# A change to a kernel

A Trainium2 kernel in Tile for eight cores. Each change is traced through the code before it is run; then its result is given, and at the end why.

## The kernel

This version passes the check below.

~~~python
import numpy as np
import ml_dtypes
import concourse.bass as bass
from concourse import mybir
F32 = mybir.dt.float32
BF16 = mybir.dt.bfloat16
F16 = mybir.dt.float16
ALU = mybir.AluOpType
ACTF = mybir.ActivationFunctionType
AX = mybir.AxisListType
HALF = 374
KT = 125
TT = 126
H = 8
D = 64
def input_shard_spec():
    return {}
def _consts():
    a = np.zeros((128, 256), np.float32)
    for col in range(256):
        j = col if col < 127 else col - 1
        if col == 127:
            a[127, col] = -1.0
            continue
        rights = 0
        while j > 0:
            parent = (j - 1) // 2
            right = j == 2 * parent + 2
            a[parent, col] = 1.0 if right else -1.0
            rights += int(right)
            j = parent
        a[127, col] = -float(rights)
    sel = np.zeros((128, 4, 8), np.float32)
    for two in range(2):
        for p in range(4):
            sel[64 * two:64 * two + 64, p, 2 * p + two] = 1.0
    return np.concatenate([np.eye(128, dtype=np.float32), a, sel.reshape(128, 32)], 1).astype(ml_dtypes.bfloat16)
def kernel(tc, ins, outs):
    nc = tc.nc
    V, S, G, T, SP = nc.vector, nc.scalar, nc.gpsimd, nc.tensor, nc.sync
    out = outs[0]
    const_d = nc.inline_tensor(_consts(), name="const_c")
    pid = nc.partition_id()
    c7 = pid // 7
    b = pid // 2
    def sv(v, lo, hi):
        return v.with_bounds(min_val=lo, max_val=hi)
    row_q = sv(b * 249 + (b // 3) * 3, 0, 750)
    row_k = sv((pid * HALF + 2992) // 3 + (pid // 4) * 2 + 2, 999, 1874)
    row_v = sv((pid * HALF + 5984) // 3 + ((pid + 6) // 8) * 2 + 4 - c7, 1998, 2872)
    row_o = sv(pid * HALF + b * 2, 0, 2624)
    q_off = sv(2 - b % 3, 0, 2)
    k_off = sv(2 - (pid * 2 + 1) % 3, 0, 2)
    v_off = sv(4 - (pid * 2 + 2) % 3 - c7 * 3, 0, 4)
    d_off = sv((pid % 2) * HALF + 2, 2, 376)
    x = ins["x"][:, :, :].rearrange("b n c -> (b n) c")
    def two_blocks(name, width):
        ap = ins[name][:]
        return bass.AP(ap.tensor, ap.offset, [[width, 128], [127 * width, 2], [1, width]])
    with (
        tc.sbuf_pool(name="w", bufs=1) as W,
        tc.sbuf_pool(name="work", bufs=2) as K,
        tc.psum_pool(name="big", bufs=3) as PB,
        tc.psum_pool(name="small", bufs=2) as PS,
    ):
        const = W.tile([128, 416], BF16, name="const")
        ident = const[:, 0:128]
        tree = const[:, 128:384]
        xq = W.tile([128, 2, 128], BF16, name="xq")
        xk = W.tile([128, 128], BF16, name="xk")
        xv = W.tile([128, 128], BF16, name="xv")
        xo = W.tile([128, 384], BF16, name="xo")
        kern = W.tile([128, 3, D], BF16, name="kern")
        wq = W.tile([65, 1536], BF16, name="wq")
        bn = W.tile([128, 4, D], BF16, name="bn")
        b0 = W.tile([128, D], BF16, name="b0")
        w0 = W.tile([128, 4, 2, D], BF16, name="w0")
        w1 = W.tile([128, 2, 65], BF16, name="w1")
        w2 = W.tile([128, 2, 4096], BF16, name="w2")
        b2 = W.tile([128, 2, D], BF16, name="b2")
        S.dma_start(out=const[:], in_=const_d[:, :])
        S.dma_start(out=kern[:], in_=ins["L0_tok_kernel"].rearrange("k c o -> c k o"))
        S.dma_start(out=bn[:, 0, :], in_=ins["L0_tok_moving_var"][None, :].to_broadcast([128, D]))
        SP.dma_start(out=xq[:126, :, :], in_=x[bass.ds(row_q, 252), :].rearrange("(g p) c -> p g c", p=126))
        SP.dma_start(out=xk[:, :], in_=x[bass.ds(row_k, 128), :])
        for i, n in ((1, "L0_tok_bias"), (2, "L0_tok_moving_mean"), (3, "L0_tok_beta")):
            S.dma_start(out=bn[:, i, :], in_=ins[n][None, :].to_broadcast([128, D]))
        G.dma_start(out=wq[:64, :], in_=ins["L0_attn_Wqkv"][:, :])
        G.dma_start(out=wq[64:65, :], in_=ins["L0_attn_bqkv"][None, :])
        SP.dma_start(out=xv[:, :], in_=x[bass.ds(row_v, 128), :])
        G.memset(xo[96:128, 128:384], 0.0)
        SP.dma_start(out=xo[0:125, :], in_=x[bass.ds(row_o, 375), :].rearrange("(p c) n -> p (c n)", c=3))
        SP.dma_start(out=xo[125:126, 0:128], in_=x[bass.ds(row_o + 375, 1), :])
        G.memset(w0[0:64, :, 1, :], 0.0)
        G.memset(w0[64:128, :, 0, :], 0.0)
        w0v = ins["L0_attn_W0"].rearrange("(d p two) o -> two d p o", p=4, two=2)
        for two in range(2):
            SP.dma_start(out=w0[64 * two:64 * two + 64, :, two, :], in_=w0v[two])
        SP.dma_start(out=b0[:], in_=ins["L0_attn_b0"][None, :].to_broadcast([128, D]))
        SP.dma_start(out=w1[:, :, 0:64], in_=two_blocks("L0_ffn_w1s", 64))
        SP.dma_start(out=w1[:, :, 64:65], in_=two_blocks("L0_ffn_b1s", 1))
        SP.dma_start(out=b2[:], in_=two_blocks("L0_ffn_b2s", 64))
        w2f = ins["L0_ffn_w2s"].rearrange("n d o -> n (d o)")
        for part in range(2):
            for blk in range(2):
                SP.dma_start(out=w2[:, blk, 2048 * part:2048 * part + 2048], in_=w2f[127 * blk:127 * blk + 128, 2048 * part:2048 * part + 2048])
        S.preload_act_table(ACTF.Sqrt)
        eps = W.tile([128, 2], F32, name="eps")
        G.memset(eps[:, 0:1], 1e-3)
        G.memset(eps[:, 1:2], 1e-5)
        mhalf = W.tile([128, 1], F32, name="mhalf")
        G.memset(mhalf[:], -0.5)
        lnT = W.tile([65, 4, 128], F16, name="lnT")
        G.memset(lnT[64:65, :, :], 1.0)
        z2T = [W.tile([65, n, KT], F16, name=f"z2T{n}") for n in (2, 1)]
        for t in z2T:
            G.memset(t[64:65, :, :], 1.0)
        qT = W.tile([128, 4, 768], F16, name="qT")
        G.memset(qT[:, :, 744:768], 0.0)
        kT = W.tile([128, 4, 384], F16, name="kT")
        vT = W.tile([128, 4, 384], F16, name="vT")
        G.memset(vT[:, :, 372:384], 0.0)
        xsO = W.tile([128, 3, TT], BF16, name="xsO")
        mine = W.tile([128, 3, D], BF16, name="mine")
        G.memset(mine[96:128, :, :], 0.0)
        ident16 = W.tile([128, 128], F16, name="ident16")
        G.tensor_copy(ident16[:], ident)
        sel = W.tile([128, 4, 8], F32, name="sel")
        G.tensor_copy(sel[:], const[:, 384:416].rearrange("q (p h) -> q p h", p=4))
        ident8 = W.tile([8, 8], F32, name="ident8")
        G.tensor_copy(ident8[:], const[0:8, 0:8])
        ks = W.tile([128, 3, D], BF16, name="ks")
        V.tensor_scalar(ks[:], kern[:], 0.0, 0.5, ALU.is_ge, ALU.subtract)
        inv4 = W.tile([128, D], F32, name="inv4")
        shift = W.tile([128, D], F32, name="shift")
        shift_b0 = W.tile([128, D], F32, name="shift_b0")
        std = W.tile([128, D], F32, name="std")
        S.activation(std[:], bn[:, 0, :], ACTF.Sqrt, bias=eps[:, 0:1])
        V.reciprocal(std[:], std[:])
        V.tensor_scalar(inv4[:], std[:], 4.0, None, ALU.mult)
        G.tensor_tensor(shift[:], bn[:, 1, :], bn[:, 2, :], ALU.subtract)
        G.tensor_tensor(shift[:], shift[:], std[:], ALU.mult)
        G.tensor_tensor(shift[:], shift[:], bn[:, 3, :], ALU.add)
        xsA = W.tile([128, 508], BF16, name="xsA")
        tp = PB.tile([128, 508], BF16, name="tp", tag="b")
        T.transpose(tp[:, 0:126], xq[:126, 0, :], ident[:126, :126])
        T.transpose(tp[:, 126:252], xq[:126, 1, :], ident[:126, :126])
        V.tensor_scalar(xsA[:, 0:252], tp[:, 0:252], 0.0, 0.5, ALU.is_ge, ALU.subtract)
        tp2 = PB.tile([128, 256], BF16, name="tp2", tag="b")
        T.transpose(tp2[:, 0:128], xk[:, :], ident)
        T.transpose(tp2[:, 128:256], xv[:, :], ident)
        V.tensor_scalar(xsA[:, 252:508], tp2[:], 0.0, 0.5, ALU.is_ge, ALU.subtract)
        starts = (0, 125, 252, 380)
        cv = PB.tile([128, 4, D], F32, name="cv", tag="b")
        for i in range(4):
            for k in range(3):
                T.matmul(cv[:TT, i, :], lhsT=xsA[:, starts[i] + k:starts[i] + k + TT], rhs=ks[:, k, :], start=k == 0, stop=k == 2)
        hA = W.tile([128, 4, D], F32, name="hA")
        ln = W.tile([128, 4, D], F16, name="ln")
        st = W.tile([128, 4, 6], F32, name="st")
        mv = W.tile([128, 4, 2], F32, name="mv")
        rs = W.tile([128, 4], F32, name="rs")
        nmr = W.tile([128, 4], F32, name="nmr")
        V.tensor_tensor(hA[:TT], cv[:TT], inv4[:TT, None, :].to_broadcast([TT, 4, D]), ALU.mult)
        V.tensor_tensor(hA[:TT], hA[:TT], shift[:TT, None, :].to_broadcast([TT, 4, D]), ALU.add)
        for i in range(4):
            V.bn_stats(st[:TT, i, :], hA[:TT, i, :])
        for i in range(4):
            V.bn_aggr(mv[:TT, i, :], st[:TT, i, :])
        S.activation(rs[:TT], mv[:TT, :, 1], ACTF.Sqrt, bias=eps[:TT, 1:2])
        V.reciprocal(rs[:TT], rs[:TT])
        S.preload_act_table(ACTF.Exp)
        V.scalar_tensor_tensor(nmr[:TT], mv[:TT, :, 0], -1.0, rs[:TT], ALU.mult, ALU.mult)
        for i in range(4):
            if i % 2 == 0:
                V.tensor_scalar(ln[:TT, i, :], hA[:TT, i, :], mv[:TT, i, 0:1], rs[:TT, i:i + 1], ALU.subtract, ALU.mult)
            else:
                S.activation(ln[:TT, i, :], hA[:TT, i, :], ACTF.Identity, bias=nmr[:TT, i:i + 1], scale=rs[:TT, i:i + 1])
        lp = PB.tile([64, 4, 128], F16, name="lp", tag="b")
        for i in (0, 1, 2, 3):
            T.transpose(lp[:, i, :TT], ln[:TT, i, :], ident16[:TT, :TT])
        V.tensor_copy(lnT[:64, :, :TT], lp[:, :, :TT])
        wr = W.tile([65, 3, 512], BF16, name="wr")
        for c in range(3):
            dst = wr[:, c, :].rearrange("j (h d) -> j d h", h=8)
            src = wq[:, c * 512:c * 512 + 512].rearrange("j (d h) -> j d h", h=8)
            if c == 0:
                G.tensor_copy(dst, src)
            else:
                S.copy(dst, src)
        def interleaved(t, p, off, n):
            return t[:, p, bass.ds(off, 3 * n)].rearrange("p (t c) -> p c t", c=3)
        def qk_proj(p):
            qp = PB.tile([128, 2, 512], F32, name="qp", tag="b")
            for c in range(3):
                T.matmul(qp[:, c // 2, (c % 2) * 250:(c % 2) * 250 + 250], lhsT=wr[:, c, 128 * p:128 * p + 128], rhs=lnT[:, 0:2, :125], start=True, stop=True)
            kp = PS.tile([128, 3, TT], F32, name="kp", tag="s")
            for c in range(3):
                T.matmul(kp[:, c, :], lhsT=wr[:, c, 128 * p:128 * p + 128], rhs=lnT[:, 2, :TT], start=True, stop=True)
            qdst = interleaved(qT, p, q_off, 250)
            V.tensor_scalar(qdst[:, 0:2, :], qp[:, 0, 0:500].rearrange("p (c t) -> p c t", c=2), 0.125, None, ALU.mult)
            S.mul(qdst[:, 2, :], qp[:, 1, 0:250], 0.125)
            S.copy(interleaved(kT, p, k_off, TT), kp[:])
        def v_proj(p):
            vp = PS.tile([128, 3, TT], F32, name="vp", tag="s")
            for c in range(3):
                T.matmul(vp[:, c, :], lhsT=wr[:, c, 128 * p:128 * p + 128], rhs=lnT[:, 3, :TT], start=True, stop=True)
            S.copy(interleaved(vT, p, v_off, TT), vp[:])
        hb = W.tile([128, 3, D], F32, name="hb")
        def own_tokens():
            G.tensor_tensor(shift_b0[:], shift[:], b0[:], ALU.add)
            op = PS.tile([128, 3, 128], BF16, name="op", tag="s")
            for c in range(3):
                T.transpose(op[:, c, :TT], xo[:TT, 128 * c:128 * c + 128], ident[:TT, :TT])
            V.tensor_scalar(xsO[:], op[:, :, :TT], 0.0, 0.5, ALU.is_ge, ALU.subtract)
            oc = PS.tile([128, 3, D], F32, name="oc", tag="s")
            for c in range(3):
                for k in range(3):
                    m, cc = (c + k) // 3, (c + k) % 3
                    T.matmul(oc[:KT, c, :], lhsT=xsO[:, cc, m:m + KT], rhs=ks[:, k, :], start=k == 0, stop=k == 2)
            V.tensor_tensor(hb[:KT], oc[:KT], inv4[:KT, None, :].to_broadcast([KT, 3, D]), ALU.mult)
            G.tensor_tensor(hb[:KT], hb[:KT], shift_b0[:KT, None, :].to_broadcast([KT, 3, D]), ALU.add)
        w1T = W.tile([65, 2, 128], BF16, name="w1T")
        def tree_weights():
            wp = PS.tile([65, 2, 128], BF16, name="wp", tag="s")
            for blk in range(2):
                T.transpose(wp[:, blk, :], w1[:, blk, :], ident)
            S.copy(w1T[:], wp[:])
            G.memset(w1T[:64, 0, 127:128], 0.0)
            G.memset(w1T[64:65, 0, 127:128], 1.0)
        Gt = [W.tile([128, H, D], F16, name=f"G{c}") for c in range(3)]
        nm = [W.tile([128, H], F32, name=f"nm{c}") for c in range(3)]
        sm = [W.tile([128, H], F32, name=f"sm{c}") for c in range(3)]
        dg = [W.tile([128, H], F32, name=f"dg{c}") for c in range(3)]
        def g_tile(c):
            gp = PS.tile([128, 512], F32, name="gp", tag="s")
            for p in range(4):
                T.matmul(gp[:KT, 128 * p:128 * p + 128], lhsT=vT[:, p, 4 + c:4 + c + 373:3], rhs=w0[:, p, :, :].rearrange("q t o -> q (t o)"), start=True, stop=True)
            S.copy(Gt[c][:KT].rearrange("p h o -> p (h o)"), gp[:KT, :])
        def attn_pair(c, p):
            sps = [PB.tile([128, 2, 512], F32, name="sp", tag="b") for _ in range(2)]
            for s in range(2):
                for two in range(2):
                    p0 = 64 * two
                    T.matmul(sps[two][:KT, s, :374], lhsT=kT[p0:p0 + 64, p, 2 + c:2 + c + 373:3], rhs=qT[p0:p0 + 64, p, 2 + 374 * s:376 + 374 * s], start=True, stop=True)
            for two in range(2):
                h = 2 * p + two
                V.tensor_reduce(nm[c][:KT, h:h + 1], sps[two][:KT, :, :374], axis=AX.XY, op=ALU.max, negate=True)
                junk = K.tile([128, 2, 374], BF16, name="junk")
                S.activation(junk[:KT], sps[two][:KT, :, :374], ACTF.Exp, bias=nm[c][:KT, h:h + 1], accum_out=sm[c][:KT, h:h + 1])
        def diag(c):
            prod = K.tile([128, 4, KT], F32, name="prod")
            qd = qT[:, :, bass.ds(d_off + c, 375)].rearrange("p h (t c) -> p h t c", c=3)[:, :, :, 0]
            G.tensor_tensor(prod[:], kT[:, :, 2 + c:2 + c + 373:3], qd, ALU.mult)
            dp = PS.tile([8, 128], F32, name="dp", tag="s")
            for p in range(4):
                T.matmul(dp[:, :KT], lhsT=sel[:, p, :], rhs=prod[:, p, :], start=p == 0, stop=p == 3)
            dT = K.tile([8, 128], F32, name="dT")
            S.copy(dT[:, :KT], dp[:, :KT])
            dq = PS.tile([128, H], F32, name="dq", tag="s")
            T.transpose(dq[:KT, :], dT[:, :KT], ident8[:])
            S.copy(dg[c][:KT], dq[:KT, :])
        aw = [W.tile([128, H], F32, name=f"aw{c}") for c in range(3)]
        h2 = [W.tile([128, D], F32, name=f"h2_{c}") for c in range(3)]
        z2 = [W.tile([128, D], F16, name=f"z2_{c}") for c in range(3)]
        def weigh(c, lo, hi):
            e = K.tile([128, H], F32, name="e")
            r = K.tile([128, H], F32, name="r")
            V.tensor_tensor(e[:KT, lo:hi], dg[c][:KT, lo:hi], nm[c][:KT, lo:hi], ALU.add)
            S.activation(e[:KT, lo:hi], e[:KT, lo:hi], ACTF.Exp)
            V.reciprocal(r[:KT, lo:hi], sm[c][:KT, lo:hi])
            V.tensor_tensor(aw[c][:KT, lo:hi], e[:KT, lo:hi], r[:KT, lo:hi], ALU.mult)
        def mix_pe(c):
            hp = PS.tile([128, D], F32, name="hp", tag="s")
            for h in range(H):
                dm = K.tile([128, KT], F16, name="dm")
                G.tensor_scalar(dm[:KT, :], ident16[:KT, :KT], aw[c][:KT, h:h + 1], None, ALU.mult)
                T.matmul(hp[:KT, :], lhsT=dm[:KT, :], rhs=Gt[c][:KT, h, :], start=h == 0, stop=h == H - 1)
            V.tensor_tensor(h2[c][:KT], hp[:KT, :], hb[:KT, c, :], ALU.add)
        def mix_dve(c, lo, hi):
            for h in range(lo, hi):
                V.scalar_tensor_tensor(h2[c][:KT], Gt[c][:KT, h, :], aw[c][:KT, h:h + 1], hb[:KT, c, :] if h == 0 else h2[c][:KT], ALU.mult, ALU.add)
        def norm2(c, zt):
            st2 = K.tile([128, 6], F32, name="st2")
            mv2 = K.tile([128, 2], F32, name="mv2")
            rs2 = K.tile([128, 1], F32, name="rs2")
            V.bn_stats(st2[:KT], h2[c][:KT])
            V.bn_aggr(mv2[:KT], st2[:KT])
            V.tensor_scalar(rs2[:KT], mv2[:KT, 1:2], 1e-5, None, ALU.add)
            G.tensor_tensor(rs2[:KT], rs2[:KT], mhalf[:KT], ALU.pow)
            V.tensor_scalar(z2[c][:KT], h2[c][:KT], mv2[:KT, 0:1], rs2[:KT], ALU.subtract, ALU.mult)
            zp = PS.tile([64, 128], F16, name="zp", tag="s")
            T.transpose(zp[:, :KT], z2[c][:KT, :], ident16[:KT, :KT])
            V.tensor_copy(zt, zp[:, :KT])
        def paths(n, zt):
            lg = PS.tile([128, 2, n], F32, name="lg", tag="s")
            for blk in range(2):
                T.matmul(lg[:, blk, :], lhsT=w1T[:, blk, :], rhs=zt, start=True, stop=True)
            g = K.tile([128, n], BF16, name=f"g{n}")
            V.tensor_scalar(g[:], lg[:, 0, :], 0.0, None, ALU.is_gt)
            al = K.tile([128, 2, n], F32, name=f"al{n}")
            S.activation(al[:], lg[:], ACTF.Abs)
            S.activation(al[:], al[:], ACTF.Gelu)
            cp = PS.tile([128, 2, n], F32, name="cp", tag="s")
            for blk in range(2):
                T.matmul(cp[:, blk, :], lhsT=tree[:, 128 * blk:128 * blk + 128], rhs=g[:], start=True, stop=True)
            pw = W.tile([128, 2, n], BF16, name=f"pw{n}")
            V.scalar_tensor_tensor(pw[:], cp[:], -0.5, al[:], ALU.is_ge, ALU.mult)
            return pw
        def leaf(c, pw, col, by_act):
            acc = PS.tile([128, D], F32, name="acc", tag="s")
            for blk in range(2):
                T.matmul(acc[:KT, :], lhsT=pw[:, blk, col:col + KT], rhs=b2[:, blk, :], start=blk == 0, stop=False)
            for q in range(4):
                we = PB.tile([128, 2, 512], F32, name="we", tag="b")
                for s in range(2):
                    for blk in range(2):
                        T.matmul(we[:KT, s, :], lhsT=pw[:, blk, col:col + KT], rhs=w2[:, blk, 1024 * q + 512 * s:1024 * q + 512 * s + 512], start=blk == 0, stop=blk == 1)
                for s in range(2):
                    zz = K.tile([128, 8, D], BF16, name="zz", bufs=4)
                    src = we[:KT, s, :].rearrange("p (d o) -> p d o", d=8)
                    d0 = 16 * q + 8 * s
                    xb = z2[c][:KT, d0:d0 + 8, None].to_broadcast([KT, 8, D])
                    if 2 * q + s in by_act:
                        ev = K.tile([128, 8, D], BF16, name="ev", bufs=3)
                        S.copy(ev[:KT], src)
                        G.tensor_tensor(zz[:KT], ev[:KT], xb, ALU.mult)
                    else:
                        V.tensor_tensor(zz[:KT], src, xb, ALU.mult)
                    for dd in range(8):
                        T.matmul(acc[:KT, :], lhsT=ident[:KT, :KT], rhs=zz[:KT, dd, :], start=False, stop=q == 3 and s == 1 and dd == 7)
            V.tensor_tensor(mine[:KT, c, :], acc[:KT, :], h2[c][:KT], ALU.add)
        of = out[:, :, :].rearrange("b n o -> (b n) o")
        every = W.tile([128, 8, 3 * D], BF16, name="every")
        grp = [list(range(8))]
        for p in range(4):
            qk_proj(p)
            attn_pair(0, p)
            if p == 1:
                own_tokens()
            if p == 2:
                tree_weights()
        for p in range(4):
            v_proj(p)
        diag(0)
        g_tile(0)
        for p in range(4):
            attn_pair(1, p)
            if p == 0:
                weigh(0, 0, 8)
                mix_pe(0)
                norm2(0, z2T[0][:64, 0, :])
        diag(1)
        g_tile(1)
        diag(2)
        g_tile(2)
        for p in range(4):
            attn_pair(2, p)
            if p == 0:
                weigh(1, 0, 8)
                mix_pe(1)
                norm2(1, z2T[0][:64, 1, :])
            if p == 2:
                weigh(2, 0, 4)
                mix_dve(2, 0, 4)
        weigh(2, 4, 8)
        mix_dve(2, 4, 8)
        norm2(2, z2T[1][:64, 0, :])
        pwa = paths(2 * KT, z2T[0][:, :, :].rearrange("p a b -> p (a b)"))
        pwb = paths(KT, z2T[1][:, 0, :])
        leaf(0, pwa, 0, (1, 4, 7))
        leaf(1, pwa, KT, (1, 4, 7))
        leaf(2, pwb, 0, (1, 4))
        with tc.collective(replica_groups=grp, shared_outs=[every[:]], sems=1) as cc:
            (recv,) = cc.sems
            cc.remote_dma_broadcast_einops(every[:], mine[:].rearrange("p c o -> p (c o)"), remote_sem=recv, repeat="R p f -> S p R f")
            cc.wait_inc(recv, 16, acquire=[every[:]])
        main = of.rearrange("(r n) o -> r n o", r=8)
        SP.dma_start(out=main[:, 0:372, :].rearrange("r (p c) o -> p r (c o)", c=3), in_=every[0:124, :, :])
        S.dma_start(out=main[:, 372:374, :].rearrange("r (p c) o -> p r (c o)", c=2), in_=every[124:125, :, 0:128])
~~~

## The check

Each version is built for the chip and then run in the instruction-level simulator with its race detector on. The run must end, and the outputs must be finite and agree with the reference within bounds. A version can fail by a data race, a semaphore race, a deadlock, NaN or inf, wrong values, a read of memory that it has not written, or a refusal by the build. The simulator fills memory that was never written with NaN and refuses most reads of bytes that still belong to an earlier tile. Tile gives a tile its slot at its first write; tiles of one tag take their slots in the order in which the code first writes them, while other ready work may be reordered; a deadlock over slots is found when the kernel is built.

## Change 1, to the kernel above

~~~diff
--- before.py
+++ after.py
@@ -40,19 +40,6 @@
     V, S, G, T, SP = nc.vector, nc.scalar, nc.gpsimd, nc.tensor, nc.sync
     out = outs[0]
     const_d = nc.inline_tensor(_consts(), name="const_c")
-    pid = nc.partition_id()
-    c7 = pid // 7
-    b = pid // 2
-    def sv(v, lo, hi):
-        return v.with_bounds(min_val=lo, max_val=hi)
-    row_q = sv(b * 249 + (b // 3) * 3, 0, 750)
-    row_k = sv((pid * HALF + 2992) // 3 + (pid // 4) * 2 + 2, 999, 1874)
-    row_v = sv((pid * HALF + 5984) // 3 + ((pid + 6) // 8) * 2 + 4 - c7, 1998, 2872)
-    row_o = sv(pid * HALF + b * 2, 0, 2624)
-    q_off = sv(2 - b % 3, 0, 2)
-    k_off = sv(2 - (pid * 2 + 1) % 3, 0, 2)
-    v_off = sv(4 - (pid * 2 + 2) % 3 - c7 * 3, 0, 4)
-    d_off = sv((pid % 2) * HALF + 2, 2, 376)
     x = ins["x"][:, :, :].rearrange("b n c -> (b n) c")
     def two_blocks(name, width):
         ap = ins[name][:]
@@ -78,21 +65,37 @@
         w1 = W.tile([128, 2, 65], BF16, name="w1")
         w2 = W.tile([128, 2, 4096], BF16, name="w2")
         b2 = W.tile([128, 2, D], BF16, name="b2")
-        S.dma_start(out=const[:], in_=const_d[:, :])
-        S.dma_start(out=kern[:], in_=ins["L0_tok_kernel"].rearrange("k c o -> c k o"))
-        S.dma_start(out=bn[:, 0, :], in_=ins["L0_tok_moving_var"][None, :].to_broadcast([128, D]))
+        S.preload_act_table_set("natural_log_exp_and_others")
+        SP.dma_start(out=bn[:, 0, :], in_=ins["L0_tok_moving_var"][None, :].to_broadcast([128, D]))
+        SP.dma_start(out=wq[:64, :], in_=ins["L0_attn_Wqkv"][:, :])
+        SP.dma_start(out=kern[:], in_=ins["L0_tok_kernel"].rearrange("k c o -> c k o"))
+        G.dma_start(out=const[:], in_=const_d[:, :])
+        V.memset(xo[96:128, 128:384], 0.0)
+        eps = W.tile([128, 3], F32, name="eps")
+        V.memset(eps[:, 0:1], 1e-3)
+        V.memset(eps[:, 1:2], 1e-5)
+        V.memset(eps[:, 2:3], float(np.log(4.0)))
+        for i, n in ((1, "L0_tok_bias"), (2, "L0_tok_moving_mean"), (3, "L0_tok_beta")):
+            G.dma_start(out=bn[:, i, :], in_=ins[n][None, :].to_broadcast([128, D]))
+        G.dma_start(out=wq[64:65, :], in_=ins["L0_attn_bqkv"][None, :])
+        pid = nc.partition_id()
+        c7 = pid // 7
+        b = pid // 2
+        def sv(v, lo, hi):
+            return v.with_bounds(min_val=lo, max_val=hi)
+        row_q = sv(b * 249 + (b // 3) * 3, 0, 750)
+        row_k = sv((pid * HALF + 2992) // 3 + (pid // 4) * 2 + 2, 999, 1874)
+        row_v = sv((pid * HALF + 5984) // 3 + ((pid + 6) // 8) * 2 + 4 - c7, 1998, 2872)
+        row_o = sv(pid * HALF + b * 2, 0, 2624)
+        q_off = sv(2 - b % 3, 0, 2)
+        k_off = sv(2 - (pid * 2 + 1) % 3, 0, 2)
+        v_off = sv(4 - (pid * 2 + 2) % 3 - c7 * 3, 0, 4)
+        d_off = sv((pid % 2) * HALF + 2, 2, 376)
         SP.dma_start(out=xq[:126, :, :], in_=x[bass.ds(row_q, 252), :].rearrange("(g p) c -> p g c", p=126))
         SP.dma_start(out=xk[:, :], in_=x[bass.ds(row_k, 128), :])
-        for i, n in ((1, "L0_tok_bias"), (2, "L0_tok_moving_mean"), (3, "L0_tok_beta")):
-            S.dma_start(out=bn[:, i, :], in_=ins[n][None, :].to_broadcast([128, D]))
-        G.dma_start(out=wq[:64, :], in_=ins["L0_attn_Wqkv"][:, :])
-        G.dma_start(out=wq[64:65, :], in_=ins["L0_attn_bqkv"][None, :])
         SP.dma_start(out=xv[:, :], in_=x[bass.ds(row_v, 128), :])
-        G.memset(xo[96:128, 128:384], 0.0)
         SP.dma_start(out=xo[0:125, :], in_=x[bass.ds(row_o, 375), :].rearrange("(p c) n -> p (c n)", c=3))
         SP.dma_start(out=xo[125:126, 0:128], in_=x[bass.ds(row_o + 375, 1), :])
-        G.memset(w0[0:64, :, 1, :], 0.0)
-        G.memset(w0[64:128, :, 0, :], 0.0)
         w0v = ins["L0_attn_W0"].rearrange("(d p two) o -> two d p o", p=4, two=2)
         for two in range(2):
             SP.dma_start(out=w0[64 * two:64 * two + 64, :, two, :], in_=w0v[two])
@@ -104,90 +107,93 @@
         for part in range(2):
             for blk in range(2):
                 SP.dma_start(out=w2[:, blk, 2048 * part:2048 * part + 2048], in_=w2f[127 * blk:127 * blk + 128, 2048 * part:2048 * part + 2048])
-        S.preload_act_table(ACTF.Sqrt)
-        eps = W.tile([128, 2], F32, name="eps")
-        G.memset(eps[:, 0:1], 1e-3)
-        G.memset(eps[:, 1:2], 1e-5)
-        mhalf = W.tile([128, 1], F32, name="mhalf")
-        G.memset(mhalf[:], -0.5)
-        lnT = W.tile([65, 4, 128], F16, name="lnT")
-        G.memset(lnT[64:65, :, :], 1.0)
-        z2T = [W.tile([65, n, KT], F16, name=f"z2T{n}") for n in (2, 1)]
-        for t in z2T:
-            G.memset(t[64:65, :, :], 1.0)
-        qT = W.tile([128, 4, 768], F16, name="qT")
-        G.memset(qT[:, :, 744:768], 0.0)
-        kT = W.tile([128, 4, 384], F16, name="kT")
-        vT = W.tile([128, 4, 384], F16, name="vT")
-        G.memset(vT[:, :, 372:384], 0.0)
-        xsO = W.tile([128, 3, TT], BF16, name="xsO")
-        mine = W.tile([128, 3, D], BF16, name="mine")
-        G.memset(mine[96:128, :, :], 0.0)
-        ident16 = W.tile([128, 128], F16, name="ident16")
-        G.tensor_copy(ident16[:], ident)
-        sel = W.tile([128, 4, 8], F32, name="sel")
-        G.tensor_copy(sel[:], const[:, 384:416].rearrange("q (p h) -> q p h", p=4))
-        ident8 = W.tile([8, 8], F32, name="ident8")
-        G.tensor_copy(ident8[:], const[0:8, 0:8])
-        ks = W.tile([128, 3, D], BF16, name="ks")
-        V.tensor_scalar(ks[:], kern[:], 0.0, 0.5, ALU.is_ge, ALU.subtract)
         inv4 = W.tile([128, D], F32, name="inv4")
         shift = W.tile([128, D], F32, name="shift")
-        shift_b0 = W.tile([128, D], F32, name="shift_b0")
-        std = W.tile([128, D], F32, name="std")
-        S.activation(std[:], bn[:, 0, :], ACTF.Sqrt, bias=eps[:, 0:1])
-        V.reciprocal(std[:], std[:])
-        V.tensor_scalar(inv4[:], std[:], 4.0, None, ALU.mult)
+        S.activation(inv4[:], bn[:, 0, :], ACTF.Ln, bias=eps[:, 0:1])
+        S.activation(inv4[:], inv4[:], ACTF.Exp, bias=eps[:, 2:3], scale=-0.5)
+        ks = W.tile([128, 3, D], BF16, name="ks")
+        ksi = W.tile([128, 3, D], F16, name="ksi")
+        V.tensor_scalar(ks[:], kern[:], 0.0, 0.5, ALU.is_ge, ALU.subtract)
+        V.tensor_tensor(ksi[:], ks[:], inv4[:, None, :].to_broadcast([128, 3, D]), ALU.mult)
         G.tensor_tensor(shift[:], bn[:, 1, :], bn[:, 2, :], ALU.subtract)
-        G.tensor_tensor(shift[:], shift[:], std[:], ALU.mult)
+        G.tensor_tensor(shift[:], shift[:], inv4[:], ALU.mult)
+        G.tensor_scalar(shift[:], shift[:], 0.25, None, ALU.mult)
         G.tensor_tensor(shift[:], shift[:], bn[:, 3, :], ALU.add)
-        xsA = W.tile([128, 508], BF16, name="xsA")
-        tp = PB.tile([128, 508], BF16, name="tp", tag="b")
-        T.transpose(tp[:, 0:126], xq[:126, 0, :], ident[:126, :126])
-        T.transpose(tp[:, 126:252], xq[:126, 1, :], ident[:126, :126])
-        V.tensor_scalar(xsA[:, 0:252], tp[:, 0:252], 0.0, 0.5, ALU.is_ge, ALU.subtract)
-        tp2 = PB.tile([128, 256], BF16, name="tp2", tag="b")
-        T.transpose(tp2[:, 0:128], xk[:, :], ident)
-        T.transpose(tp2[:, 128:256], xv[:, :], ident)
-        V.tensor_scalar(xsA[:, 252:508], tp2[:], 0.0, 0.5, ALU.is_ge, ALU.subtract)
-        starts = (0, 125, 252, 380)
-        cv = PB.tile([128, 4, D], F32, name="cv", tag="b")
-        for i in range(4):
-            for k in range(3):
-                T.matmul(cv[:TT, i, :], lhsT=xsA[:, starts[i] + k:starts[i] + k + TT], rhs=ks[:, k, :], start=k == 0, stop=k == 2)
-        hA = W.tile([128, 4, D], F32, name="hA")
+        lnT = W.tile([65, 4, 128], F16, name="lnT")
+        ones = W.tile([1, 128], F32, name="ones")
+        V.memset(ones[:], 1.0)
+        V.memset(lnT[64:65, :, :], 1.0)
+        ident16 = W.tile([128, 128], F16, name="ident16")
+        V.tensor_copy(ident16[:], ident)
+        wr = W.tile([65, 3, 512], BF16, name="wr")
+        for c in range(3):
+            dst = wr[:, c, :].rearrange("j (h d) -> j d h", h=8)
+            src = wq[:, c * 512:c * 512 + 512].rearrange("j (d h) -> j d h", h=8)
+            if c == 0:
+                V.tensor_copy(dst, src)
+            else:
+                S.copy(dst, src)
+        xsA = W.tile([128, 512], BF16, name="xsA")
+        V.memset(xsA[:, 252:256], 0.5)
         ln = W.tile([128, 4, D], F16, name="ln")
         st = W.tile([128, 4, 6], F32, name="st")
         mv = W.tile([128, 4, 2], F32, name="mv")
         rs = W.tile([128, 4], F32, name="rs")
         nmr = W.tile([128, 4], F32, name="nmr")
-        V.tensor_tensor(hA[:TT], cv[:TT], inv4[:TT, None, :].to_broadcast([TT, 4, D]), ALU.mult)
-        V.tensor_tensor(hA[:TT], hA[:TT], shift[:TT, None, :].to_broadcast([TT, 4, D]), ALU.add)
-        for i in range(4):
-            V.bn_stats(st[:TT, i, :], hA[:TT, i, :])
-        for i in range(4):
-            V.bn_aggr(mv[:TT, i, :], st[:TT, i, :])
-        S.activation(rs[:TT], mv[:TT, :, 1], ACTF.Sqrt, bias=eps[:TT, 1:2])
-        V.reciprocal(rs[:TT], rs[:TT])
-        S.preload_act_table(ACTF.Exp)
-        V.scalar_tensor_tensor(nmr[:TT], mv[:TT, :, 0], -1.0, rs[:TT], ALU.mult, ALU.mult)
-        for i in range(4):
-            if i % 2 == 0:
-                V.tensor_scalar(ln[:TT, i, :], hA[:TT, i, :], mv[:TT, i, 0:1], rs[:TT, i:i + 1], ALU.subtract, ALU.mult)
-            else:
-                S.activation(ln[:TT, i, :], hA[:TT, i, :], ACTF.Identity, bias=nmr[:TT, i:i + 1], scale=rs[:TT, i:i + 1])
-        lp = PB.tile([64, 4, 128], F16, name="lp", tag="b")
-        for i in (0, 1, 2, 3):
-            T.transpose(lp[:, i, :TT], ln[:TT, i, :], ident16[:TT, :TT])
-        V.tensor_copy(lnT[:64, :, :TT], lp[:, :, :TT])
-        wr = W.tile([65, 3, 512], BF16, name="wr")
-        for c in range(3):
-            dst = wr[:, c, :].rearrange("j (h d) -> j d h", h=8)
-            src = wq[:, c * 512:c * 512 + 512].rearrange("j (d h) -> j d h", h=8)
-            if c == 0:
-                G.tensor_copy(dst, src)
-            else:
-                S.copy(dst, src)
+        def tokens(srcs, col, groups, cvs, pool, tag):
+            tp = pool.tile([128, 256], BF16, name="tp", tag=tag)
+            at = 0
+            for s in srcs:
+                n = s.shape[0]
+                T.transpose(tp[:, at:at + n], s, ident[:n, :n])
+                at += n
+            V.tensor_scalar(xsA[:, col:col + at], tp[:, 0:at], 0.0, 0.5, ALU.is_ge, ALU.subtract)
+            for i, first in groups:
+                for k in range(3):
+                    T.matmul(cvs[:TT, i, :], lhsT=xsA[:, first + k:first + k + TT], rhs=ksi[:, k, :], start=k == 0, stop=False)
+                T.matmul(cvs[:TT, i, :], lhsT=ones[:, :TT], rhs=shift[0:1, :], start=False, stop=True)
+        def normalize(lo, hi, cvs):
+            for i in range(lo, hi):
+                V.bn_stats(st[:TT, i, :], cvs[:TT, i, :])
+            for i in range(lo, hi):
+                V.bn_aggr(mv[:TT, i, :], st[:TT, i, :])
+            S.activation(rs[:TT, lo:hi], mv[:TT, lo:hi, 1], ACTF.Ln, bias=eps[:TT, 1:2])
+            S.activation(rs[:TT, lo:hi], rs[:TT, lo:hi], ACTF.Exp, scale=-0.5)
+            V.scalar_tensor_tensor(nmr[:TT, lo:hi], mv[:TT, lo:hi, 0], -1.0, rs[:TT, lo:hi], ALU.mult, ALU.mult)
+            for i in range(lo, hi):
+                if i % 2 == 0:
+                    V.tensor_scalar(ln[:TT, i, :], cvs[:TT, i, :], mv[:TT, i, 0:1], rs[:TT, i:i + 1], ALU.subtract, ALU.mult)
+                else:
+                    S.activation(ln[:TT, i, :], cvs[:TT, i, :], ACTF.Identity, bias=nmr[:TT, i:i + 1], scale=rs[:TT, i:i + 1])
+            lp = PS.tile([64, 4, 128], F16, name="lp", tag="s")
+            for i in range(lo, hi):
+                T.transpose(lp[:, i, :TT], ln[:TT, i, :], ident16[:TT, :TT])
+            V.tensor_copy(lnT[:64, lo:hi, :TT], lp[:, lo:hi, :TT])
+        cv = PB.tile([128, 4, D], F32, name="cv", tag="b")
+        tokens([xq[:126, 0, :], xq[:126, 1, :]], 0, ((0, 0), (1, 125)), cv, PS, "s")
+        tokens([xk[:, :]], 256, ((2, 256),), cv, PS, "s")
+        normalize(0, 3, cv)
+        tokens([xv[:, :]], 384, ((3, 384),), cv, PS, "s")
+        normalize(3, 4, cv)
+        z2T = [W.tile([65, n, KT], F16, name=f"z2T{n}") for n in (2, 1)]
+        for t in z2T:
+            G.memset(t[64:65, :, :], 1.0)
+        qT = W.tile([128, 4, 768], F16, name="qT")
+        kT = W.tile([128, 4, 384], F16, name="kT")
+        vT = W.tile([128, 4, 384], F16, name="vT")
+        G.memset(qT[:, :, 744:768], 0.0)
+        G.memset(vT[:, :, 372:384], 0.0)
+        G.memset(w0[0:64, :, 1, :], 0.0)
+        G.memset(w0[64:128, :, 0, :], 0.0)
+        mhalf = W.tile([128, 1], F32, name="mhalf")
+        G.memset(mhalf[:], -0.5)
+        sel = W.tile([128, 4, 8], F32, name="sel")
+        G.tensor_copy(sel[:], const[:, 384:416].rearrange("q (p h) -> q p h", p=4))
+        shift_b0 = W.tile([128, D], F32, name="shift_b0")
+        G.tensor_tensor(shift_b0[:], shift[:], b0[:], ALU.add)
+        xsO = W.tile([128, 3, TT], BF16, name="xsO")
+        mine = W.tile([128, 3, D], BF16, name="mine")
+        G.memset(mine[96:128, :, :], 0.0)
         def interleaved(t, p, off, n):
             return t[:, p, bass.ds(off, 3 * n)].rearrange("p (t c) -> p c t", c=3)
         def qk_proj(p):
@@ -199,16 +205,18 @@
                 T.matmul(kp[:, c, :], lhsT=wr[:, c, 128 * p:128 * p + 128], rhs=lnT[:, 2, :TT], start=True, stop=True)
             qdst = interleaved(qT, p, q_off, 250)
             V.tensor_scalar(qdst[:, 0:2, :], qp[:, 0, 0:500].rearrange("p (c t) -> p c t", c=2), 0.125, None, ALU.mult)
+            S.copy(interleaved(kT, p, k_off, TT), kp[:])
             S.mul(qdst[:, 2, :], qp[:, 1, 0:250], 0.125)
-            S.copy(interleaved(kT, p, k_off, TT), kp[:])
         def v_proj(p):
             vp = PS.tile([128, 3, TT], F32, name="vp", tag="s")
             for c in range(3):
                 T.matmul(vp[:, c, :], lhsT=wr[:, c, 128 * p:128 * p + 128], rhs=lnT[:, 3, :TT], start=True, stop=True)
-            S.copy(interleaved(vT, p, v_off, TT), vp[:])
+            if p % 2 == 0:
+                V.tensor_copy(interleaved(vT, p, v_off, TT), vp[:])
+            else:
+                S.copy(interleaved(vT, p, v_off, TT), vp[:])
         hb = W.tile([128, 3, D], F32, name="hb")
         def own_tokens():
-            G.tensor_tensor(shift_b0[:], shift[:], b0[:], ALU.add)
             op = PS.tile([128, 3, 128], BF16, name="op", tag="s")
             for c in range(3):
                 T.transpose(op[:, c, :TT], xo[:TT, 128 * c:128 * c + 128], ident[:TT, :TT])
@@ -225,69 +233,69 @@
             wp = PS.tile([65, 2, 128], BF16, name="wp", tag="s")
             for blk in range(2):
                 T.transpose(wp[:, blk, :], w1[:, blk, :], ident)
-            S.copy(w1T[:], wp[:])
+            V.tensor_copy(w1T[:], wp[:])
             G.memset(w1T[:64, 0, 127:128], 0.0)
             G.memset(w1T[64:65, 0, 127:128], 1.0)
         Gt = [W.tile([128, H, D], F16, name=f"G{c}") for c in range(3)]
         nm = [W.tile([128, H], F32, name=f"nm{c}") for c in range(3)]
         sm = [W.tile([128, H], F32, name=f"sm{c}") for c in range(3)]
-        dg = [W.tile([128, H], F32, name=f"dg{c}") for c in range(3)]
+        dg = W.tile([128, 3, H], F32, name="dg")
         def g_tile(c):
             gp = PS.tile([128, 512], F32, name="gp", tag="s")
             for p in range(4):
                 T.matmul(gp[:KT, 128 * p:128 * p + 128], lhsT=vT[:, p, 4 + c:4 + c + 373:3], rhs=w0[:, p, :, :].rearrange("q t o -> q (t o)"), start=True, stop=True)
-            S.copy(Gt[c][:KT].rearrange("p h o -> p (h o)"), gp[:KT, :])
-        def attn_pair(c, p):
-            sps = [PB.tile([128, 2, 512], F32, name="sp", tag="b") for _ in range(2)]
+            if c == 0:
+                S.copy(Gt[c][:KT].rearrange("p h o -> p (h o)"), gp[:KT, :])
+            else:
+                V.tensor_copy(Gt[c][:KT].rearrange("p h o -> p (h o)"), gp[:KT, :])
+        def attn(c, h):
+            p, p0 = h // 2, 64 * (h % 2)
+            sp = PB.tile([128, 2, 512], F32, name="sp", tag="b")
             for s in range(2):
-                for two in range(2):
-                    p0 = 64 * two
-                    T.matmul(sps[two][:KT, s, :374], lhsT=kT[p0:p0 + 64, p, 2 + c:2 + c + 373:3], rhs=qT[p0:p0 + 64, p, 2 + 374 * s:376 + 374 * s], start=True, stop=True)
-            for two in range(2):
-                h = 2 * p + two
-                V.tensor_reduce(nm[c][:KT, h:h + 1], sps[two][:KT, :, :374], axis=AX.XY, op=ALU.max, negate=True)
-                junk = K.tile([128, 2, 374], BF16, name="junk")
-                S.activation(junk[:KT], sps[two][:KT, :, :374], ACTF.Exp, bias=nm[c][:KT, h:h + 1], accum_out=sm[c][:KT, h:h + 1])
-        def diag(c):
-            prod = K.tile([128, 4, KT], F32, name="prod")
-            qd = qT[:, :, bass.ds(d_off + c, 375)].rearrange("p h (t c) -> p h t c", c=3)[:, :, :, 0]
-            G.tensor_tensor(prod[:], kT[:, :, 2 + c:2 + c + 373:3], qd, ALU.mult)
-            dp = PS.tile([8, 128], F32, name="dp", tag="s")
-            for p in range(4):
-                T.matmul(dp[:, :KT], lhsT=sel[:, p, :], rhs=prod[:, p, :], start=p == 0, stop=p == 3)
-            dT = K.tile([8, 128], F32, name="dT")
-            S.copy(dT[:, :KT], dp[:, :KT])
-            dq = PS.tile([128, H], F32, name="dq", tag="s")
-            T.transpose(dq[:KT, :], dT[:, :KT], ident8[:])
-            S.copy(dg[c][:KT], dq[:KT, :])
+                T.matmul(sp[:KT, s, :374], lhsT=kT[p0:p0 + 64, p, 2 + c:2 + c + 373:3], rhs=qT[p0:p0 + 64, p, 2 + 374 * s:376 + 374 * s], start=True, stop=True)
+            V.tensor_reduce(nm[c][:KT, h:h + 1], sp[:KT, :, :374], axis=AX.XY, op=ALU.max, negate=True)
+            junk = K.tile([128, 2, 374], BF16, name="junk")
+            S.activation(junk[:KT], sp[:KT, :, :374], ACTF.Exp, bias=nm[c][:KT, h:h + 1], accum_out=sm[c][:KT, h:h + 1])
+        def diag():
+            dq = PS.tile([128, 3, H], F32, name="dq", tag="s")
+            for c in range(3):
+                prod = K.tile([128, 4, KT], F32, name="prod", bufs=3)
+                qd = qT[:, :, bass.ds(d_off + c, 375)].rearrange("p h (t c) -> p h t c", c=3)[:, :, :, 0]
+                G.tensor_tensor(prod[:], kT[:, :, 2 + c:2 + c + 373:3], qd, ALU.mult)
+                for p in range(4):
+                    T.matmul(dq[:KT, c, :], lhsT=prod[:, p, :], rhs=sel[:, p, :], start=p == 0, stop=p == 3)
+            V.tensor_copy(dg[:KT], dq[:KT])
         aw = [W.tile([128, H], F32, name=f"aw{c}") for c in range(3)]
         h2 = [W.tile([128, D], F32, name=f"h2_{c}") for c in range(3)]
         z2 = [W.tile([128, D], F16, name=f"z2_{c}") for c in range(3)]
         def weigh(c, lo, hi):
             e = K.tile([128, H], F32, name="e")
             r = K.tile([128, H], F32, name="r")
-            V.tensor_tensor(e[:KT, lo:hi], dg[c][:KT, lo:hi], nm[c][:KT, lo:hi], ALU.add)
+            V.tensor_tensor(e[:KT, lo:hi], dg[:KT, c, lo:hi], nm[c][:KT, lo:hi], ALU.add)
             S.activation(e[:KT, lo:hi], e[:KT, lo:hi], ACTF.Exp)
             V.reciprocal(r[:KT, lo:hi], sm[c][:KT, lo:hi])
             V.tensor_tensor(aw[c][:KT, lo:hi], e[:KT, lo:hi], r[:KT, lo:hi], ALU.mult)
-        def mix_pe(c):
+        def mix(c, parts):
             hp = PS.tile([128, D], F32, name="hp", tag="s")
-            for h in range(H):
-                dm = K.tile([128, KT], F16, name="dm")
-                G.tensor_scalar(dm[:KT, :], ident16[:KT, :KT], aw[c][:KT, h:h + 1], None, ALU.mult)
-                T.matmul(hp[:KT, :], lhsT=dm[:KT, :], rhs=Gt[c][:KT, h, :], start=h == 0, stop=h == H - 1)
+            for eng, lo, hi in parts:
+                weigh(c, lo, hi)
+                gm = K.tile([128, H, D], F16, name="gm")
+                eng.tensor_tensor(gm[:KT, lo:hi, :], Gt[c][:KT, lo:hi, :], aw[c][:KT, lo:hi, None].to_broadcast([KT, hi - lo, D]), ALU.mult)
+                for h in range(lo, hi):
+                    T.matmul(hp[:KT, :], lhsT=ident16[:KT, :KT], rhs=gm[:KT, h, :], start=h == 0, stop=h == H - 1)
             V.tensor_tensor(h2[c][:KT], hp[:KT, :], hb[:KT, c, :], ALU.add)
-        def mix_dve(c, lo, hi):
-            for h in range(lo, hi):
-                V.scalar_tensor_tensor(h2[c][:KT], Gt[c][:KT, h, :], aw[c][:KT, h:h + 1], hb[:KT, c, :] if h == 0 else h2[c][:KT], ALU.mult, ALU.add)
-        def norm2(c, zt):
+        def norm2(c, zt, on_act):
             st2 = K.tile([128, 6], F32, name="st2")
             mv2 = K.tile([128, 2], F32, name="mv2")
             rs2 = K.tile([128, 1], F32, name="rs2")
             V.bn_stats(st2[:KT], h2[c][:KT])
             V.bn_aggr(mv2[:KT], st2[:KT])
-            V.tensor_scalar(rs2[:KT], mv2[:KT, 1:2], 1e-5, None, ALU.add)
-            G.tensor_tensor(rs2[:KT], rs2[:KT], mhalf[:KT], ALU.pow)
+            if on_act:
+                S.activation(rs2[:KT], mv2[:KT, 1:2], ACTF.Ln, bias=eps[:KT, 1:2])
+                S.activation(rs2[:KT], rs2[:KT], ACTF.Exp, scale=-0.5)
+            else:
+                G.tensor_scalar(rs2[:KT], mv2[:KT, 1:2], 1e-5, None, ALU.add)
+                G.tensor_tensor(rs2[:KT], rs2[:KT], mhalf[:KT], ALU.pow)
             V.tensor_scalar(z2[c][:KT], h2[c][:KT], mv2[:KT, 0:1], rs2[:KT], ALU.subtract, ALU.mult)
             zp = PS.tile([64, 128], F16, name="zp", tag="s")
             T.transpose(zp[:, :KT], z2[c][:KT, :], ident16[:KT, :KT])
@@ -307,70 +315,81 @@
             pw = W.tile([128, 2, n], BF16, name=f"pw{n}")
             V.scalar_tensor_tensor(pw[:], cp[:], -0.5, al[:], ALU.is_ge, ALU.mult)
             return pw
-        def leaf(c, pw, col, by_act):
-            acc = PS.tile([128, D], F32, name="acc", tag="s")
-            for blk in range(2):
-                T.matmul(acc[:KT, :], lhsT=pw[:, blk, col:col + KT], rhs=b2[:, blk, :], start=blk == 0, stop=False)
-            for q in range(4):
-                we = PB.tile([128, 2, 512], F32, name="we", tag="b")
-                for s in range(2):
-                    for blk in range(2):
-                        T.matmul(we[:KT, s, :], lhsT=pw[:, blk, col:col + KT], rhs=w2[:, blk, 1024 * q + 512 * s:1024 * q + 512 * s + 512], start=blk == 0, stop=blk == 1)
-                for s in range(2):
-                    zz = K.tile([128, 8, D], BF16, name="zz", bufs=4)
-                    src = we[:KT, s, :].rearrange("p (d o) -> p d o", d=8)
-                    d0 = 16 * q + 8 * s
-                    xb = z2[c][:KT, d0:d0 + 8, None].to_broadcast([KT, 8, D])
-                    if 2 * q + s in by_act:
-                        ev = K.tile([128, 8, D], BF16, name="ev", bufs=3)
-                        S.copy(ev[:KT], src)
-                        G.tensor_tensor(zz[:KT], ev[:KT], xb, ALU.mult)
-                    else:
-                        V.tensor_tensor(zz[:KT], src, xb, ALU.mult)
-                    for dd in range(8):
-                        T.matmul(acc[:KT, :], lhsT=ident[:KT, :KT], rhs=zz[:KT, dd, :], start=False, stop=q == 3 and s == 1 and dd == 7)
-            V.tensor_tensor(mine[:KT, c, :], acc[:KT, :], h2[c][:KT], ALU.add)
+        pws, accs, wes, zzs = {}, {}, {}, {}
+        def leaf_weights(c, q):
+            pw, col = pws[c]
+            we = wes[c, q] = PB.tile([128, 2, 512], F32, name="we", tag="b")
+            for s in range(2):
+                for blk in range(2):
+                    T.matmul(we[:KT, s, :], lhsT=pw[:, blk, col:col + KT], rhs=w2[:, blk, 1024 * q + 512 * s:1024 * q + 512 * s + 512], start=blk == 0, stop=blk == 1)
+        def leaf_scale(c, q):
+            we = wes.pop((c, q))
+            zzs[c, q] = []
+            for s in (1, 0):
+                zz = K.tile([128, 8, D], BF16, name="zz", bufs=6)
+                src = we[:KT, s, :].rearrange("p (d o) -> p d o", d=8)
+                d0 = 16 * q + 8 * s
+                xb = z2[c][:KT, d0:d0 + 8, None].to_broadcast([KT, 8, D])
+                if s == 1:
+                    ev = K.tile([128, 8, D], BF16, name="ev", bufs=3)
+                    S.copy(ev[:KT], src)
+                    G.tensor_tensor(zz[:KT], ev[:KT], xb, ALU.mult)
+                else:
+                    V.tensor_tensor(zz[:KT], src, xb, ALU.mult)
+                zzs[c, q].insert(0, zz)
+        def leaf_sum(c, q):
+            if q == 0:
+                pw, col = pws[c]
+                accs[c] = PS.tile([128, D], F32, name="acc", tag="s")
+                for blk in range(2):
+                    T.matmul(accs[c][:KT, :], lhsT=pw[:, blk, col:col + KT], rhs=b2[:, blk, :], start=blk == 0, stop=False)
+            for s, zz in enumerate(zzs.pop((c, q))):
+                for dd in range(8):
+                    T.matmul(accs[c][:KT, :], lhsT=ident[:KT, :KT], rhs=zz[:KT, dd, :], start=False, stop=q == 3 and s == 1 and dd == 7)
+            if q == 3:
+                V.tensor_tensor(mine[:KT, c, :], accs[c][:KT, :], h2[c][:KT], ALU.add)
         of = out[:, :, :].rearrange("b n o -> (b n) o")
         every = W.tile([128, 8, 3 * D], BF16, name="every")
         grp = [list(range(8))]
-        for p in range(4):
-            qk_proj(p)
-            attn_pair(0, p)
-            if p == 1:
-                own_tokens()
-            if p == 2:
-                tree_weights()
+        qk_proj(0)
+        for h in range(H):
+            if h % 2 == 0 and h < 6:
+                qk_proj(h // 2 + 1)
+            attn(0, h)
         for p in range(4):
             v_proj(p)
-        diag(0)
+        diag()
+        own_tokens()
         g_tile(0)
-        for p in range(4):
-            attn_pair(1, p)
-            if p == 0:
-                weigh(0, 0, 8)
-                mix_pe(0)
-                norm2(0, z2T[0][:64, 0, :])
-        diag(1)
-        g_tile(1)
-        diag(2)
-        g_tile(2)
-        for p in range(4):
-            attn_pair(2, p)
-            if p == 0:
-                weigh(1, 0, 8)
-                mix_pe(1)
-                norm2(1, z2T[0][:64, 1, :])
-            if p == 2:
-                weigh(2, 0, 4)
-                mix_dve(2, 0, 4)
-        weigh(2, 4, 8)
-        mix_dve(2, 4, 8)
-        norm2(2, z2T[1][:64, 0, :])
+        for h in range(H):
+            attn(1, h)
+            if h == 1:
+                mix(0, [(G, 0, 8)])
+                norm2(0, z2T[0][:64, 0, :], False)
+            if h == 3:
+                g_tile(1)
+            if h == 5:
+                g_tile(2)
+                tree_weights()
+        for h in range(H):
+            attn(2, h)
+            if h == 1:
+                mix(1, [(G, 0, 8)])
+                norm2(1, z2T[0][:64, 1, :], False)
+        mix(2, [(G, 0, 5), (V, 5, 8)])
+        norm2(2, z2T[1][:64, 0, :], True)
         pwa = paths(2 * KT, z2T[0][:, :, :].rearrange("p a b -> p (a b)"))
-        pwb = paths(KT, z2T[1][:, 0, :])
-        leaf(0, pwa, 0, (1, 4, 7))
-        leaf(1, pwa, KT, (1, 4, 7))
-        leaf(2, pwb, 0, (1, 4))
+        pws[0], pws[1] = (pwa, 0), (pwa, KT)
+        units = [(c, q) for c in range(3) for q in range(4)]
+        for u in units[:3]:
+            leaf_weights(*u)
+        for n, u in enumerate(units):
+            if n == 1:
+                pws[2] = (paths(KT, z2T[1][:, 0, :]), 0)
+            leaf_scale(*u)
+            if n + 3 < len(units):
+                leaf_weights(*units[n + 3])
+            leaf_sum(*u)
         with tc.collective(replica_groups=grp, shared_outs=[every[:]], sems=1) as cc:
             (recv,) = cc.sems
             cc.remote_dma_broadcast_einops(every[:], mine[:].rearrange("p c o -> p (c o)"), remote_sem=recv, repeat="R p f -> S p R f")
~~~

### Trace

1. The hunks, in order.
   - `partition_id` and the offsets move below the first loads, formulas unchanged.
   - Loads change queue: `wq[:64]`, `kern`, `bn[:,0]` go to SP; `const` and the other `bn` rows go to G. `xo`'s memset goes to V, and `w0`'s memsets move after its loads. `eps` grows to three columns, and a table set is preloaded by name.
   - `std` and `hA` go. `inv4` comes from Ln and Exp, and `ksi` (F16) and `ones` are new. `tokens` and `normalize` use `cv` (tag "b") with `tp`, `lp` (tag "s").
   - `qk_proj` swaps two ACT operations; some evacuations move to V.
   - `attn` is per head, `diag` covers three c in one `dq`, `mix` replaces `mix_pe` and `mix_dve`, and `norm2` gets an ACT variant.
   - The leaf stage is split in three with a lookahead of three units, and `paths(KT, ...)` runs inside it.

2. Loads. Does a moved DMA now cast, which only the G queue may do? `wq` and `Wqkv` leave G for SP. The input dtype is not printed, but SP already loads `ins["L0_attn_W0"]` into the BF16 `w0`, and S loaded `kern` as BF16, so the weights appear to be BF16 and the copy plain. `const_d` is BF16 on both sides. Nothing printed gives `Wqkv` a dtype of its own.

3. Overlaps of memsets with loads. `V.memset(xo[96:128, 128:384], 0.0)` still precedes the `xo` loads in code, so the 0:125 load lands on top and row 125 keeps zeros in 128:384. For `w0`, the loads write [0:64,:,0,:] and [64:128,:,1,:]; the later memsets write [0:64,:,1,:] and [64:128,:,0,:]. These are disjoint, so the new order erases nothing.

4. Batch-norm algebra. exp(-0.5·ln(var+1e-3)+ln 4) is 4/std, as before. `shift` is (bias−mean)·(4/std)·0.25+beta, the old value. `ksi` is ±0.5·4/std and the inputs are ±0.5, so `cv` holds the scaled sum and the ones row adds `shift`. F16 rounds `ksi` by about 2^-11, the size of the rounding that `ln` already takes. The residual path in `own_tokens` still uses `ks` with the fp32 `inv4`, so the rounding reaches only attention.

5. Convolution columns. Group 0 reads 0:128. Group 1 starts at 125, and k=2 reads 127:253, so column 252 is needed: `V.memset(xsA[:, 252:256], 0.5)` writes it. It influences only row 125, which `lnT[:, 0:2, :125]` leaves out. Group 2 reads 256:384 and group 3 384:512; `tokens` fills exactly these. Every column read has a writer.

6. Operands of these matmuls. BF16 `xsA` with F16 `ksi` is the kind of pair that `wr` with `lnT` already is. `ones[:, :TT]` and `shift[0:1, :]` are both F32 on partition 0, giving [126,64]. All land in `cv`, 4·64·4 = 1024 bytes, one bank.

7. Do the `cv` groups spoil each other? The Trainium skill's PSUM page says a first matmul clears written bits over the whole bank in its quadrants, not data. Group i runs start at k=0, then two taps, then the ones row, before group i+1 starts. Group 3 starts after 0 to 2 are complete; their data stay. No open group loses its bits.

8. Bank conflicts on `cv`. `normalize(0, 3, cv)` reads it on V and on ACT (i=1), while the next `tokens` writes column 3. All three touch one bank of one tile, and a same-bank pair on two engines is serialized by the dependency tracking. `lg` in `paths` is read by V and ACT on those terms as well. No unordered pair remains.

9. PSUM space. PB is 3 slots of 4 KiB, six banks; PS is 2 slots of one bank. The largest PS tiles are `gp` at 2048 bytes, and `lg`, `cp` at 2·250·4 = 2000. `dq` is 96 bytes. Total eight banks. In SBUF, `gm` adds 2 KiB, a third `prod` 2000 bytes, two `zz` 2 KiB; growth is small.

10. Early slot order. Tag "s" goes tp, tp, lp, tp, lp, each released by V before its slot is needed. Tag "b" goes cv, qp0, qp1, sp0, sp1, qp2; each consumer depends on nothing later. `qk_proj(1)` ahead of `attn(0,0)` touches p=1 of `qT`, not p=0. The last projection, p=3, is issued at h=4, before heads 6 and 7.

11. Interleaved writes. The `qT` memset at 744:768 is still coded before the copy ending at 750 to 752. `vT`'s memset at 372:384 precedes copies that end between 378 and 382, on V for even p and S for odd p. Reads reach 4+2+372 = 378, written in either case. `kT` reads 2 to 376; the copy covers at least 2 to 377. `qd` reaches 378+372 = 750, inside the memset's range.

12. `diag`. lhsT `prod` [128,125] and rhs `sel` [128,8] give [125,8] directly, so the old transpose and `ident8` are unnecessary. Three groups run one after another; `dg[:KT]` is wholly written before `weigh`. It runs after all four p of `qT` and `kT`.

13. `mix`. For c=2, G scales heads 0 to 4 and V heads 5 to 7, each in its own `gm`; matmuls read only heads that were written. Start is at h=0, stop at h=7, and no other PS tile is first written while `hp` is open. `hb` and `Gt[0]` precede `mix(0)`; `Gt[1]`, `Gt[2]` come at h=3 and h=5 of the second loop. All eight heads of c are finished when it is mixed. GpSimd touches only SBUF here.

14. Leaf lookahead. Three `we` tiles fill PB. At n=0, `leaf_scale` reads `we(0,0)`, then `we(0,3)` takes its slot. At n=5 `units[8]`=(2,0) needs `pws[2]`, set at n=1. At n=8, `units[11]` is issued, the last. `zzs` gets s=1 then s=0 inserted at the front, so the sum sees s=0, 1 and stops on the right matmul. Six `zz` slots hold three units.

15. Does `paths` at n=1 lock up tag "s"? `acc` of c=0 holds one slot until n=3. `lg` takes the other. `cp` needs a slot while `acc` is open: `lg` is read only by the compare and by Abs, neither of which needs `cp`, so its slot returns and `cp` takes it. Slots come from a free pool, not strict rotation. `cp` releases after `pw`; `acc` of c=1 comes after c=0 has been read. The cycle never closes.

16. ACT functions. The skill's ScalarE page names `natural_log_exp_and_others` as holding both exp and ln. Later Abs and Gelu need a load, as before. The preload's builder call itself cannot be checked on the printed lines. Ln inputs carry +1e-3 or +1e-5 against variances, hence positive.

17. Weighing. The riskiest new access is `cp` beside the open `acc` with two slots; `S.activation(al[:], lg[:], ACTF.Abs)` ends `lg`'s life first and closes it. Residual risks are the leaf decisions `is_gt` under slightly changed rounding, and `Wqkv`'s unseen dtype. No fault was found, so a pass is forecast.

Verdict before the run: it passes the check (chance of passing: 82 in 100).

### Result

The version passed the check.

## Why change 1 passed

A near version read memory that it had not written, or went out of bounds:

~~~text
concourse.bass_interp.WorkerFailure: Worker process crashed during simulation: 1 (exit code 1), 2 (exit code 1), 3 (exit code 1), 5 (exit code 1), 6 (exit code 1), 7 (exit code 1), 8 (exit code 1)
Worker 1 raised RuntimeError: Attempt to read data for sbuf tensor xsA_176 (id: 28) accessed memory that's partially uninitialized
(The other workers' errors are in this exception's `raised`, and on stderr.)
~~~

From that version to this one:

~~~diff
--- before.py
+++ after.py
@@ -71,4 +71,5 @@
         SP.dma_start(out=kern[:], in_=ins["L0_tok_kernel"].rearrange("k c o -> c k o"))
         G.dma_start(out=const[:], in_=const_d[:, :])
+        V.memset(xo[96:128, 128:384], 0.0)
         eps = W.tile([128, 3], F32, name="eps")
         V.memset(eps[:, 0:1], 1e-3)
@@ -133,5 +134,6 @@
             else:
                 S.copy(dst, src)
-        xsA = W.tile([128, 508], BF16, name="xsA")
+        xsA = W.tile([128, 512], BF16, name="xsA")
+        V.memset(xsA[:, 252:256], 0.5)
         ln = W.tile([128, 4, D], F16, name="ln")
         st = W.tile([128, 4, 6], F32, name="st")
@@ -170,7 +172,7 @@
         cv = PB.tile([128, 4, D], F32, name="cv", tag="b")
         tokens([xq[:126, 0, :], xq[:126, 1, :]], 0, ((0, 0), (1, 125)), cv, PS, "s")
-        tokens([xk[:, :]], 252, ((2, 252),), cv, PS, "s")
+        tokens([xk[:, :]], 256, ((2, 256),), cv, PS, "s")
         normalize(0, 3, cv)
-        tokens([xv[:, :]], 380, ((3, 380),), cv, PS, "s")
+        tokens([xv[:, :]], 384, ((3, 384),), cv, PS, "s")
         normalize(3, 4, cv)
         z2T = [W.tile([65, n, KT], F16, name=f"z2T{n}") for n in (2, 1)]
@@ -182,5 +184,4 @@
         G.memset(qT[:, :, 744:768], 0.0)
         G.memset(vT[:, :, 372:384], 0.0)
-        G.memset(xo[96:128, 128:384], 0.0)
         G.memset(w0[0:64, :, 1, :], 0.0)
         G.memset(w0[64:128, :, 0, :], 0.0)
~~~

The easiest place to break was the last tap of group 1. With `first` = 125, k = 2 and `TT` = 126, the lhsT is `xsA[:, 127:253]`, so column 252 is needed. The first `tokens` call writes only columns 0:252. In the starting kernel both `tensor_scalar` writes, 0:252 and 252:508, stood before any `cv` matmul, so column 252 was filled.

The new code multiplies after each piece, and one added line keeps that read right: `V.memset(xsA[:, 252:256], 0.5)` gives column 252 a finite value first. The later pieces move to 256 and 384 in a tile 512 wide, clear of the filled columns. The column reaches only output row 125 of group 1, which `lnT[:, 0:2, :125]` leaves out.

The near version had a tile 508 wide, no memset, and `xk` at 252. Column 252 was then first written by the second `tokens` call, after group 1's matmul in the code. Its message, `xsA_176` "partially uninitialized", names the tensor but no column. By the code it can only be column 252: the other columns of that read are already written, group 0 reads only 0:128, and groups 2 and 3 stay within columns their own calls fill. The diff also moves `xo`'s memset back ahead of the `xo` loads; coded after them, it would have zeroed columns 128:384 of rows 96 to 124, a separate fault that the message shown does not report.

The rule comes from the check: a version can fail by a read of memory that it has not written. The columns come from the code.

On a chip. No chip run of this version is shown, and a pass in the simulator leaves that open.

The trace in hindsight. The forecast was right. Step 5 decided it: "k=2 reads 127:253, so column 252 is needed", closed by the memset. One loose step: 16 says "Later Abs and Gelu need a load", which holds for the pair, but the Trainium skill's ScalarE page puts abs in every set as filler, so of the two only Gelu forces a switch; the verdict is unaffected. Step 17 names `cp` beside `acc` as riskiest, while the near run failed on `xsA`.

Steps 2 and 16 rested on an unprinted `Wqkv` dtype and a preload call that could not be checked on the printed lines. The pass settles that the build accepts both, and that the F16 `ksi` rounding stays within the check's bounds.

To carry over. When one batch of shifted-window matmuls is split so that each piece is multiplied as it arrives, compute the last column of each window and find its writer before that matmul, even where the affected output row is discarded.
